# A change to a kernel

A Trainium2 kernel in raw Bass. Each change is traced through the code before it is run; then its result is given, and at the end why.

## The inputs

The reference program's inputs, by name, type and shape:

~~~text
x: float32 [1250, 768]
src: int32 [21250]
dst: int32 [21250]
edge_weight1: float32 [21250, 1]
L0_gnn_W_ah: float32 [768, 768]
L0_gnn_b_ah: float32 [768]
L0_gnn_W0: float32 [768, 768]
L0_gnn_a_src0: float32 [4, 192]
L0_gnn_a_dst0: float32 [4, 192]
L0_gnn_b0: float32 [768]
L0_gnn_W1: float32 [768, 768]
L0_gnn_a_src1: float32 [4, 192]
L0_gnn_a_dst1: float32 [4, 192]
L0_gnn_b1: float32 [768]
L0_gnn_W2: float32 [768, 768]
L0_gnn_a_src2: float32 [4, 192]
L0_gnn_a_dst2: float32 [4, 192]
L0_gnn_b2: float32 [768]
L0_gnn_W_out: float32 [2304, 768]
L0_gnn_b_out: float32 [768]
L0_mix_w_qkv: float32 [2304, 768]
L0_mix_w_proj: float32 [768, 768]
L0_mix_b_proj: float32 [768]
L0_mix_proj_mat: float32 [256, 64]
L0_ffn_switch_w: float32 [768, 8]
L0_ffn_switch_b: float32 [8]
L0_ffn_w1: float32 [8, 768, 384]
L0_ffn_b1: float32 [8, 384]
L0_ffn_w2: float32 [8, 384, 768]
L0_ffn_b2: float32 [8, 768]
~~~

## The kernel

This version passes the check below. Parts that the changes do not touch are left out, as marked.

~~~python
import itertools
from contextlib import ExitStack
import concourse.bass as bass
from concourse import mybir
ALU = mybir.AluOpType
ACT = mybir.ActivationFunctionType
AX = mybir.AxisListType
F32 = mybir.dt.float32
BF16 = mybir.dt.bfloat16
I32 = mybir.dt.int32
U32 = mybir.dt.uint32
U16 = mybir.dt.uint16
N, D, E = 1250, 768, 21250
P = 128
NT = -(-N // P)
KD = D // 128
LAYERS, GH, GC = 3, 4, 192
LH = LAYERS * GH
# ... lines 19 to 21 left out
HEADS, HD, FEATS = 12, 64, 256
# ... lines 23 to 27 left out
RATIO = FEATS ** -0.5
# ... lines 29 to 33 left out
EP = 125
CHUNKS = E // EP
TABLES = 2
# ... lines 37 to 42 left out
TURN = 32
WIDE = D + 8
BIG = 3e38
# ... lines 46 to 52 stand in the diff
ITEMS = 2 * SPLITS
HROWS = D // 2
# ... lines 55 to 62 left out
def rows(t):
    return min(P, N - t * P)
def at(t):
    return slice(t * P, t * P + rows(t))
# ... lines 67 to 72 stand in the diff
    for i in range(n + max(lag for lag, _ in stages)):
        for lag, stage in stages:
            if 0 <= i - lag < n:
                yield from stage(i - lag)
        for _ in range(ticks):
            yield None
def paced(*tracks):
    live = [[iter(steps), rate, 0.0] for steps, rate in tracks]
    while live:
        for track in list(live):
            track[2] += track[1]
            while track[2] >= 1:
                track[2] -= 1
                for step in track[0]:
                    if step is None:
                        break
                    yield step
                else:
                    live.remove(track)
# ... lines 92 to 104 stand in the diff
                yield "a_in", l + 1
            if 0 <= t - 2 < KD and l + 1 < LAYERS:
                yield "w_part", KD * (l + 1) + t - 2
            if l + 1 == LAYERS:
                if 0 <= t - 1 < KD:
                    yield "w_load", 24 + t - 1
                if 0 <= t - 2 < KD:
                    yield "w_split", 24 + t - 2
            yield "h", NT * l + t
            yield None
    yield "as_rows", 0
    yield None
def key_steps():
    for i in range(GROUPS):
        if i == 0:
            yield "keys_turn", 0
        if i + 1 < GROUPS:
            yield "keys_turn", i + 1
        yield "same", i
# ... lines 124 to 150 stand in the diff
        for half in range(2):
            yield "v", 2 * t + half
            yield None
        if t >= NT - 2:
            yield "w_load", 30 + t - NT + 2
# ... lines 156 to 209 left out
def attention_steps(done):
    def edge_z(i):
# ... lines 212 to 216 left out
    def of_half(name):
        def stage(i):
# ... lines 219 to 232 left out
def mix_steps(done):
# ... lines 234 to 240 left out
    def of(*names):
        def stage(n):
# ... lines 243 to 247 left out
    def of_two(name):
        def stage(n):
# ... lines 250 to 275 left out
def row_block(block):
    def whole(*names):
        def stage(i):
# ... lines 279 to 358 left out
class Waits:
    def __init__(self, engine, signals):
        self.engine, self.signals, self.passed = engine, signals, {}
    def wait_ge(self, name, value):
        if self.passed.get(name, 0) < value:
# ... lines 364 to 370 stand in the diff
tab_in0 tab_in1 counted count_copied count_turned absent_in ab_in0 ab_in1 edge_max shift_v shift_turned
shift_out node_bias node_out0 node_out1 mix_bias_in x_biased b1_in bo_in switch_in w1_in0
w1_in1 w1_in2 w1_in3 w1_in4 w2_in0 w2_in1 w2_in2 w2_in3 w2_in4 b2_in0 b2_in1 b2_in2 mixed_in0 mixed_in1 x2 x2_norm
x2_root xf_ready f_hi route_v route_exp rank_turned rank_rows ranks beat slotted rows_out map_mm mapped own own_out base_in0 base_in1 base_in2 base_in3 ended slots_in0 slots_in1
slots_in2 slots_in3 slots_turned slots_hi slots_lo gelu out2_mm expert_row expert_out0 expert_out1 expert_out2
expert_out3 iotas iota_f keys_turned ident_half k_in0
# ... lines 377 to 383 stand in the diff
    "row_in1": ("w_in1", 224), "x_again0": ("a_in1", 32), "x_again1": ("w_in2", 224), "mixed_out0": ("h_out0", 160),
    "mixed_out1": ("h_out1", 160),
    "dash_mm": ("x1_mm", 18), "out_mm": ("h_mm", 60), "row_turned": ("turned", 20), "row_mm": ("v_mm", 20),
    "gather_mm": ("qk_mm", 36), "acc_done": ("norm_mm", 36), "feat_used": ("top_mm", 60),
    "f_turned": ("count_turned", 20), "logit_mm": ("as_turned", 10), "hid_mm": ("asd_in", 30),
    "mix_exp": ("x1_relu", 18), "edge_exp": ("h_hi", 30), "acc_copied": ("qk_hi", 36), "att_scaled": ("x1_hi", 18),
    "out_hi": ("w_hi", 42), "row_hi": ("turned_hi", 20), "context_in": ("count_copied", 10), "edge_w": ("x1_lo", 18),
    "q_max": ("turned_lo", 20), "q_feat": ("qk_lo", 36), "out_lo": ("w_lo", 42),
    "row_lo": ("xn_ready", 10), "node_inv": ("wa_sum", 36), "att_inv": ("k_max", 60), "row_sum": ("h_set", 6),
}
def program(nc, x, src_rows, dst_rows, src_cols, dst_cols, W_ah, b_ah, Wg, a_src, a_dst, bg, W_out, b_out,
            wT_qkv, wT_proj, b_proj, projT, switch_w, switch_b, w1, b1_cols, w2, b2, out):
    ctx = ExitStack()
    with ctx:
        T, V, A, G = nc.tensor, nc.vector, nc.scalar, nc.gpsimd
        sem = {name: ctx.enter_context(nc.semaphore(name)) for name in SIGNALS}
        sem.update({name: sem[first] for name, (first, _) in TAKEN_OVER.items()})
# ... lines 401 to 403 left out
        tables = [dram(f"table{i}", (N * N + EP, 1), U16) for i in range(TABLES)]
# ... lines 405 to 415 left out
        cursor = [base]
        def size(shape, dt):
            n = {F32: 4, BF16: 2, I32: 4, U32: 4, U16: 2}[dt]
            for s in shape[1:]:
                n *= s
            return -(-n // 32) * 32
        def put(name, shape, dt=F32):
            t = nc.alloc_sbuf_tensor_at(name, shape, dt, offset=cursor[0])
            cursor[0] += size(shape, dt)
            return t
        r_zero = cursor[0] + 512
        ident, zero, ones, halves = put("ident", [128, 128]), put("zero", [128, D]), put("ones", [128, 128]), put("halves", [128, 2])
        asd = put("asd", [P, NT, 8 * LAYERS])
        r_spent = cursor[0]
        as_low = put("as_low", [P, NT, LH])
        diag, k_shift = put("diag", [P, 2, NT, HEADS]), put("k_shift", [P, NT, HEADS])
        feats = [put(f"feats_{p}", [128, 2 * FEATS], BF16) for p in ("hi", "lo")]
        m_col, eps = put("m_col", [P, LH, NT]), put("eps", [P, 1])
# ... lines 434 to 437 left out
        cursor[0] = over
# ... lines 439 to 443 left out
        place, amount16 = put("place", [EP, CHUNKS], U32), put("amount16", [EP, CHUNKS], U16)
        spare_i, spare = put("spare_i", [EP, 1], I32), put("spare", [EP, 1])
        assert cursor[0] <= after_count
        cursor[0] = over
# ... lines 448 to 461 left out
        assert cursor[0] <= after_count
# ... lines 463 to 469 stand in the diff
        assert cursor[0] <= r_b
        cursor[0] = r_a
        absent = put("absent", [P, NT, N], BF16)
        att1 = put("att1", [P, NT, 128])
        assert cursor[0] <= r_b
        cursor[0] = r_a
# ... lines 476 to 479 left out
        cursor[0] = r_a
# ... lines 481 to 483 left out
        cursor[0] = r_b
# ... lines 485 to 487 left out
        cursor[0] = r_b
        base_row = [put(f"base_row{i}", [P, D]) for i in range(4)]
        cursor[0] = r_b
        xnT = [put(f"xnT_{p}", [128, KD, N], BF16) for p in ("hi", "lo")]
        assert cursor[0] <= r_c
        cursor[0] = r_b
# ... lines 494 to 498 left out
        cursor[0] = r_b
# ... lines 500 to 503 left out
        cursor[0] = r_c
        wg = [[put(f"wg{i}_{p}", [128, KD, WIDE], BF16) for p in ("hi", "lo")] for i in range(2)]
        r_d = cursor[0]
        cursor[0] = r_c
# ... lines 508 to 512 left out
        cursor[0] = r_c
# ... lines 514 to 516 left out
        cursor[0] = r_c
# ... lines 518 to 522 left out
        cursor[0] = r_c
# ... lines 524 to 526 left out
        cursor[0] = r_c
# ... lines 528 to 530 left out
        cursor[0] = r_d
        stage = [put(f"stage{i}", [128, WIDE]) for i in range(3)]
        r5 = cursor[0]
        xn = [put(f"xn{i}", [P, D]) for i in range(2)]
# ... lines 535 to 538 left out
        stats = put("stats1", [P, NT, 16])
        after = cursor[0]
        cursor[0] = r5
# ... lines 542 to 547 left out
        r_e = max(after, cursor[0])
        cursor[0] = r_d
        sT_low = put("sT_low", [128, KD // 2, SLOTS])
        after_features = cursor[0]
        cursor[0] = r_d
        w_o.insert(0, [put(f"w_o0_{p}", [128, KD, D], BF16) for p in ("hi", "lo")])
        assert cursor[0] <= after_features
        cursor[0] = r_d
# ... lines 556 to 561 left out
        cursor[0] = r_d
# ... lines 563 to 566 left out
        cursor[0] = r_d
# ... lines 568 to 573 left out
        cursor[0] = after_features
        hb1 = put("hb1", [P, NT, HW])
        rb1 = [put(f"shift_b1{j}", [P, N]) for j in range(2)]
        assert cursor[0] <= r_e
        cursor[0] = r_e
# ... lines 579 to 584 stand in the diff
        cursor[0] = after_features
        w1s.append(put("w1_1", [128, KD, F]))
        w2s.append(put("w2_1", [128, KF, D]))
# ... lines 588 to 591 left out
        cursor[0] = r_f
        att = [put("att0", [P, NT, 128]), att1]
        cursor[0] = r_f
        st2 = [put(f"st2_{i}", [128, D]) for i in range(2)]
        shift = put("shift", [P, NT, TURN])
        shift_t = put("shift_t", [P, NT, TURN])
        mz, ms = put("mz", [P, NT, GH]), put("ms", [P, NT, GH])
        r_g = cursor[0]
        ab = [put(f"ab{i}", [P, N]) for i in range(2)]
# ... lines 601 to 606 stand in the diff
        orow = [put(f"orow{i}", [128, D]) for i in range(2)]
        assert cursor[0] <= r_g
        cursor[0] = r_turned
        orow += [put(f"orow{i}", [128, D]) for i in (2, 3)]
        cursor[0] = r_g
        bo = put("bo", [P, D])
        cursor[0] = r_g
# ... lines 614 to 616 left out
        cursor[0] = r_spent
        hT = [put(f"hT{i}", [128, KF, CAP]) for i in range(2)]
        assert cursor[0] <= over
        cursor[0] = r_zero
        sr.append(put("sr3", [P, D]))
        identP = ident[0:P, 0:P]
        half_bank = [b[:, :].bitcast(BF16) for b in bank]
        def ident_of(t):
            return ident[0:rows(t), 0:rows(t)]
# ... lines 626 to 631 stand in the diff
            if j < 24:
                l, k = divmod(j - 6, KD)
                return Wg[l][k * 128:(k + 1) * 128, :]
            if j < 30:
                k = j - 24
                return wT_qkv[k * 128:(k + 1) * 128, 2 * D:3 * D]
            n = j - 30
            c = (1 - n % 2) * D + (n // 2) * 128
            return wT_qkv[:, c:c + 128].rearrange("(k p) c -> p k c", p=128)
# ... lines 641 to 647 stand in the diff
            if j < 30:
                return buf[:, 0:D], [w[:, j - 24, :] for w in wv]
            return buf[:, 0:D].rearrange("p (k c) -> p k c", k=KD), [w[:, :, :] for w in wq[(j - 30) % 2]]
        def out_from(jj):
            block, k = divmod(jj, KD)
# ... lines 653 to 681 left out
        def tensor_program(engine):
# ... lines 683 to 687 left out
            def keys_turn(i):
                pe.wait_ge("pool_set", 2)
                pe.wait_ge("keys", 1)
                pe.wait_ge("same_key", KEYS_TURNED * (i - 1))
# ... lines 692 to 696 left out
            def turn(t):
                R = rows(t)
                pe.wait_ge("pool_set", 2)
                pe.wait_ge("xn_ready", t + 1)
                for g in range(2):
                    i = 2 * t + g
                    pe.wait_ge("turned_lo", i - 1)
                    for k in range(3):
                        kk = 3 * g + k
                        ins = T.transpose(bank[6 + i % 2][:, k * P:k * P + R], xn[t % 2][0:R, kk * 128:(kk + 1) * 128],
# ... lines 707 to 716 stand in the diff
                    ins = three(bank[n % 4][:, 0:c1 - c0], [w[:, k, ms] for w in wg[0]],
                                [v[:, k, c0:c1] for v in xnT], k == 0, k == KD - 1)
                ins.then_inc(sem["x1_mm"], 1)
            def h(i):
                l, t = divmod(i, NT)
                R = rows(t)
                pe.wait_ge("x1_lo", NC * KD)
                for half in range(2):
                    n = 2 * i + half
                    r = NC * KD + n
                    if n < 4:
                        pe.wait_ge("x1_relu", r - 3)
# ... lines 729 to 734 left out
                    for k in range(KD):
                        pe.wait_ge("w_lo", KD * (l + 1) + k + 1)
# ... lines 737 to 758 left out
            def qk(m, part):
                n = m // NC
                c0, c1 = chunk(m)
# ... lines 762 to 771 left out
            def norms(m):
                c0, c1 = chunk(m)
# ... lines 774 to 811 left out
            def gather(i):
                lh, half, pair = item(i)
                H = i // SPLITS
# ... lines 815 to 980 left out
            mine = dict(keys_turn=keys_turn, turn=turn, x1=x1, h=h, as_rows=as_rows_, v=v, qk=qk, norms=norms, k_top=k_top, top_turn=top_turn, top_spread=top_spread,
# ... lines 982 to 984 left out
            for name, *where in ORDER:
                if name in mine:
                    mine[name](*where)
        def vector_program(engine):
# ... lines 989 to 995 stand in the diff
            def keys(_):
                ve.wait_ge("edge_cols_in", 32)
                V.scalar_tensor_tensor(key_c[:, :], cols[0][:, :], float(N), cols[1][:, :], ALU.mult,
# ... lines 999 to 1018 stand in the diff
                V.reciprocal(r, u).then_inc(sem["ln_stat"], 1)
                ve.wait_ge("ln_stat", n + 2)
                V.tensor_tensor(u, v, r, ALU.mult).then_inc(sem["ln_stat"], 1)
                ve.wait_ge("ln_stat", n + 3)
                V.tensor_tensor(u, u, r, ALU.mult).then_inc(sem["ln_stat"], 1)
                ve.wait_ge("ln_stat", n + 4)
# ... lines 1025 to 1036 stand in the diff
                    i = 2 * t + g
                    ks = slice(3 * g, 3 * g + 3)
                    ps = bank[6 + i % 2][:, 0:3 * P].rearrange("p (k n) -> p k n", k=3)[:, :, 0:R]
                    ve.wait_ge("turned_hi", i + 1)
# ... lines 1041 to 1050 stand in the diff
                    ve.wait_ge("h_set", i + 1)
                    V.memset(b[:, :, GC:GC + 1], 1.0).then_inc(sem["h_set"], 1)
            def w_part(p):
                l, k = divmod(p, KD)
                j = 6 + p
                buf = stage[j % 3]
                ve.wait_ge(f"w_in{j % 3}", 16 * (j // 3 + 1))
                ve.wait_ge(f"a_in{l % 2}", 32 * (l // 2 + 1))
                for s in range(2):
                    n = 2 * p + s
                    ve.wait_ge("wa_sum", n - 1)
                    for hh in range(GH):
                        hs = slice(hh * GC, (hh + 1) * GC)
                        c = D + 4 * s + hh
                        ins = V.tensor_tensor_reduce(out=wa_tmp[n % 2][:, hs], in0=buf[:, hs],
                                                     in1=a_row[l % 2][s][:, hs], scale=1.0, scalar=0.0, op0=ALU.mult,
                                                     op1=ALU.add, accum_out=buf[:, c:c + 1])
# ... lines 1068 to 1074 stand in the diff
                                ALU.subtract).then_inc(sem["x1_lo"], 1)
            def h(i):
                l, t = divmod(i, NT)
# ... lines 1078 to 1081 left out
                ve.wait_ge("h_set", 6)
# ... lines 1083 to 1085 left out
                V.tensor_copy(asd[0:R, t, 8 * l:8 * l + 8], b[0:R, HROWS:HROWS + 8]).then_inc(sem["asd_in"], 1)
            def as_rows_(_):
                for t in range(NT):
                    R = rows(t)
                    ve.wait_ge("as_turned", t + 1)
                    V.tensor_copy(as_row_sb[:, at(t)], bank[6 + t % 2][0:8 * LAYERS, 0:R]).then_inc(sem["as_row"], 1)
                ve.wait_ge("asd_in", NT * LAYERS)
                for l in range(LAYERS):
                    V.tensor_scalar(as_low[:, :, 4 * l:4 * l + 4], asd[:, :, 8 * l:8 * l + 4], SLOPE - 1.0, None,
                                    ALU.mult).then_inc(sem["as_low_in"], 1)
            def same_(i):
                ve.wait_ge("keys", 2)
                ve.wait_ge("keys_turned", i + 1)
                for c in range(KEYS_TURNED * i, min(KEYS_TURNED * (i + 1), CHUNKS)):
                    j = c % KEYS_TURNED
                    ve.wait_ge("same_key", c - 1)
                    V.scalar_tensor_tensor(same[c % 2][:, :], bank[4 + i % 2][0:EP, j * EP:(j + 1) * EP],
                                           key_c[:, c:c + 1], later[:, :], ALU.is_equal, ALU.mult,
                                           accum_out=amount[:, c:c + 1]).then_inc(sem["same_key"], 1)
            def place_(q):
                cs = slice(q * CP, min((q + 1) * CP, CHUNKS))
                ve.wait_ge("same_key", cs.stop)
                V.tensor_scalar(moved[:, cs], key_c[:, cs], spare[:, 0:1], None, ALU.subtract).then_inc(sem["keys"], 1)
                V.scalar_tensor_tensor(amount16[:, cs], amount[:, cs], LATER, amount[:, cs], ALU.is_lt, ALU.mult)
                ve.wait_ge("keys", 2 + 2 * q + 1)
                V.scalar_tensor_tensor(moved[:, cs], amount[:, cs], LATER, moved[:, cs], ALU.is_lt,
                                       ALU.mult).then_inc(sem["keys"], 1)
                ve.wait_ge("keys", 2 + 2 * q + 2)
                V.tensor_scalar(place[:, cs], moved[:, cs], spare[:, 0:1], None, ALU.add).then_inc(sem["placed"], 1)
# ... lines 1115 to 1124 left out
            def qk_split(m):
                c0, c1 = chunk(m)
# ... lines 1127 to 1130 left out
            def norms(m):
                n = m // NC
                which, pair = 1 - n % 2, n // 2
                c0, c1 = chunk(m)
                t0 = c0 // P
# ... lines 1136 to 1177 left out
            def edge_max(i):
# ... lines 1179 to 1183 left out
                V.tensor_tensor_reduce(out=junk[0:R, :], in0=ab[lh % 2][0:R, :], in1=absent[0:R, t, :],
                                       scale=1.0, scalar=-BIG, op0=ALU.add, op1=ALU.max,
# ... lines 1186 to 1206 left out
            def edge_z(i):
# ... lines 1208 to 1220 left out
                ins.then_inc(sem["edge_z"], 1)
# ... lines 1222 to 1228 left out
            def finish(H):
# ... lines 1230 to 1309 left out
            def new_x(t):
                R = rows(t)
                st = stats3[0:R, t, :]
# ... lines 1313 to 1391 left out
            def ranked(_):
# ... lines 1393 to 1415 left out
                for a, of_token in enumerate((idx[:, :], pm[:, 1, :])):
                    V.tensor_tensor(in_tile[:, :, a * SLOT_TILES:(a + 1) * SLOT_TILES], on_tile[:, :, :],
                                    of_token.unsqueeze(2).broadcast_to([P, NT, SLOT_TILES]),
                                    ALU.mult).then_inc(sem["slotted"], 1)
                V.tensor_tensor(pm[:, 5, :], pm[:, 4, :], pm[:, 1, :], ALU.mult).then_inc(sem["slotted"], 1)
                ve.wait_ge("slotted", 11)
                V.tensor_tensor(pm[:, 6, :], pm[:, 1, :], pm[:, 5, :], ALU.subtract).then_inc(sem["slotted"], 1)
# ... lines 1423 to 1440 left out
            def expert_out(e):
                ve.wait_ge(f"b2_in{e % 3}", 16 * (e // 3 + 1))
                for part, (r0, r1) in enumerate(PARTS):
# ... lines 1444 to 1452 left out
                    ve.wait_ge("expert_row", 2 * j + 2)
                    ve.wait_ge(f"base_in{j % 4}", 16 * (j // 4 + 1))
# ... lines 1455 to 1461 stand in the diff
                        x_bias=x_bias, row_split=row_split, row_add=row_add,
                        expert_setup=expert_setup, new_x=new_x, new_norm=new_norm, logits=logits, route=route,
                        rank=rank, ranked=ranked, mapped=mapped, own=own_, slots_turn=slots_turn,
                        expert_out=expert_out)
            for name, *where in ORDER:
                if name in mine:
                    mine[name](*where)
        def scalar_program(engine):
            se = Waits(engine, sem)
# ... lines 1471 to 1480 stand in the diff
                    i = 2 * t + g
                    se.wait_ge("turned", i + 1)
                    A.activation(xnT[0][:, 3 * g:3 * g + 3, at(t)],
                                 bank[6 + i % 2][:, 0:3 * P].rearrange("p (k n) -> p k n", k=3)[:, :, 0:R],
                                 ACT.Copy).then_inc(sem["turned_hi"], 1)
            def w_split(j):
                buf, parts = w_views(j)
                se.wait_ge(f"w_in{j % 3}", 16 * (j // 3 + 1))
                if 24 <= j < 30:
                    se.wait_ge("h_mm", 2 * NT * (LAYERS - 1))
                if j >= 32:
                    se.wait_ge("qk_mm", NC * (j - 31))
                if j == 30:
                    se.wait_ge("feats_hi", 1)
                A.activation(parts[0], buf, ACT.Copy).then_inc(sem["w_hi"], 1)
            def w_part(p):
                l = p // KD
                buf, parts = w_views(6 + p)
                if l == 1:
                    se.wait_ge("x1_mm", NC * KD)
                if l == 2:
                    se.wait_ge("h_mm", 2 * NT)
# ... lines 1503 to 1509 stand in the diff
                se.wait_ge("x1_mm", n + 1)
                se.wait_ge("x1_lo", n - 1)
                A.activation(f, bank[n % 4][:, 0:c1 - c0], ACT.Relu, bias=b_col[:, m:m + 1]).then_inc(sem["x1_relu"], 1)
                se.wait_ge("x1_relu", n + 1)
                A.activation(x1T[0][:, m, c0:c1], f, ACT.Copy).then_inc(sem["x1_hi"], 1)
            def h(i):
                l, t = divmod(i, NT)
                R = rows(t)
                se.wait_ge("h_set", 6)
# ... lines 1519 to 1524 left out
            def feats_in(_):
                se.wait_ge("feats_in", 32)
                A.activation(feats[0][:, :], pf[:, :], ACT.Copy).then_inc(sem["feats_hi"], 1)
# ... lines 1528 to 1537 left out
            def qk_split(m):
                n = m // NC
                c0, c1 = chunk(m)
# ... lines 1541 to 1543 left out
                A.activation(sq[m % 3][:, 0:c1 - c0], b, ACT.Square).then_inc(sem["qk_square"], 1)
# ... lines 1545 to 1577 left out
            def exps(pair, kind, t):
# ... lines 1579 to 1586 left out
                for hh in range(2):
                    bias = (k_shift[0:R, t, 2 * pair + hh:2 * pair + hh + 1] if kind == "k"
# ... lines 1589 to 1608 left out
            def context_(pair):
                se.wait_ge("feat_used", dash_of(pair, "k", NT - 1) + 1)
                se.wait_ge("out_mm", NT * pair)
                A.activation(context[:, :, :, :],
                             bank[7][:, 0:MT * 2 * (HD + 1)].rearrange("p (m h d) -> p m h d", m=MT, h=2), ACT.Copy,
                             scale=RATIO * RATIO).then_inc(sem["context_in"], 1)
# ... lines 1615 to 1642 left out
            def new_norm(t):
                se.wait_ge("x2_norm", 6 * t + 1)
                A.activation(stats3[:, t, 15:16], stats3[:, t, 13:14], ACT.Sqrt).then_inc(sem["x2_root"], 1)
# ... lines 1646 to 1653 left out
            def route(t):
                R = rows(t)
                se.wait_ge("route_v", ROUTE_STEPS * t + 3)
                A.activation(ex[0:R, t, :], ex[0:R, t, :], ACT.Exp).then_inc(sem["route_exp"], 1)
# ... lines 1658 to 1670 left out
            def hidden(e):
                se.wait_ge("b1_in", 16)
                se.wait_ge("out2_mm", 4 * (e - 1))
                for f in range(KF):
                    i = KF * e + f
# ... lines 1676 to 1682 stand in the diff
                        slots_turn=slots_turn, hidden=hidden)
            for name, *where in ORDER:
                if name in mine:
                    mine[name](*where)
        def gpsimd_program(engine):
            ge = Waits(engine, sem)
            G.memset(ident[:, :], 0.0).then_inc(sem["pool_set"], 1)
            ge.wait_ge("pool_set", 1)
            G.affine_select(out=ident[:, :], in_=ident[:, :], compare_op=ALU.not_equal, fill=1.0, base=0,
                            pattern=[[-1, 128]], channel_multiplier=1).then_inc(sem["pool_set"], 1)
            G.memset(later[:, :], 1.0).then_inc(sem["pool_set"], 1)
            ge.wait_ge("pool_set", 3)
            G.affine_select(out=later[:, :], in_=later[:, :], compare_op=ALU.is_ge, fill=LATER, base=0,
# ... lines 1696 to 1710 stand in the diff
                                pattern=[[0, 1]], channel_multiplier=-1).then_inc(sem["pool_set"], 1)
# ... lines 1712 to 1717 stand in the diff
                for c in range(q * CP, min((q + 1) * CP, CHUNKS)):
                    i = c % TABLES
                    ge.wait_ge(f"scatter{i}", 16 * (c // TABLES))
                    G.indirect_dma_start(tables[i], bass.IndirectOffsetOnAxis(place[:, c:c + 1], axis=0),
                                         amount16[:, c:c + 1], None, compute_op=ALU.add).then_inc(sem[f"scatter{i}"], 16)
            def finish(H):
                lh, half = divmod(H, 2)
                nb = node[half]
                ge.wait_ge(f"bg_in{lh % 2}", 16 * (lh // 2 + 1))
                ge.wait_ge("node_inv", 2 * H + 2)
# ... lines 1728 to 1733 left out
                ge.wait_ge("node_scaled", H + 1)
# ... lines 1735 to 1739 left out
            def expert_setup(_):
                ge.wait_ge("node_out0", 16 * LH)
                ge.wait_ge("node_out1", 32 * LH)
                G.iota(iota8i[:, :], pattern=[[1, EXPERTS]], base=0, channel_multiplier=0).then_inc(sem["iotas"], 1)
                G.iota(idx_i[:, :], pattern=[[P, NT]], base=0, channel_multiplier=1).then_inc(sem["iotas"], 1)
                G.iota(iota_i[:, :], pattern=[[1, WIDEST]], base=0, channel_multiplier=0).then_inc(sem["iotas"], 1)
                G.memset(earlier[:, :], 1.0).then_inc(sem["pool_set"], 1)
                ge.wait_ge("pool_set", 9)
                G.affine_select(out=earlier[:, :], in_=earlier[:, :], compare_op=ALU.is_gt, fill=0.0, base=0,
                                pattern=[[-1, P]], channel_multiplier=1).then_inc(sem["pool_set"], 1)
            def slots_in(j):
                n = slots_of(j)[2]
                ge.wait_ge("rows_out", 32 * NT)
                ge.wait_ge("mapped", 1)
                ge.wait_ge("slots_turned", 2 * (j - 3))
# ... lines 1755 to 1757 left out
            def base_in(j):
                n = slots_of(j)[2]
                ge.wait_ge("own_out", 16 * NT)
                ge.wait_ge("ended", j - 3)
# ... lines 1762 to 1764 left out
            def expert_out(e):
                for j in range(2 * e, 2 * e + 2):
                    n = slots_of(j)[2]
                    ge.wait_ge("mapped", 2)
                    ge.wait_ge("ended", j + 1)
# ... lines 1770 to 1776 stand in the diff
                    mine[name](*where)
        def sync_program(engine):
            sy = Waits(engine, sem)
            S = nc.sync
# ... lines 1781 to 1792 stand in the diff
                    if ahead < KD * LAYERS:
                        w_load(6 + ahead)
            def a_in(l):
                sy.wait_ge("wa_sum", 2 * KD * (l - 1))
                for s, d in enumerate((a_src, a_dst)):
                    S.dma_start(a_row[l % 2][s][:, :],
                                d[l].rearrange("h c -> (h c)").partition_broadcast(128)).then_inc(sem[f"a_in{l % 2}"], 16)
            def h(i):
# ... lines 1801 to 1803 left out
                S.dma_start(h_rows[l, at(t), :, :], h_out[i % 3][0:rows(t), :, :]).then_inc(sem[f"h_out{i % 3}"], 16)
# ... lines 1805 to 1819 left out
            def qk_store(n):
                sy.wait_ge("qk_lo", NC * (n + 1))
                S.dma_start(qk_rows[1 - n % 2, n // 2], qk_out[n % 2][:, :, :]).then_inc(sem[f"qk_out{n % 2}"], 16)
            def count_(t):
                R = rows(t)
                sy.wait_ge("h_mm", 2 * NT * LAYERS)
                sy.wait_ge("scatter0", 16 * (CHUNKS - CHUNKS // TABLES))
                sy.wait_ge("scatter1", 16 * (CHUNKS // TABLES))
# ... lines 1828 to 1850 left out
            def head_in(lh):
# ... lines 1852 to 1863 left out
                full, rest = by_tiles(h_rows[l, :, hh, :], 0, NT)
                S.dma_start(hb[lh % 2][:, 0:FULL, :], full).then_inc(sem[f"h_in{lh % 2}"], 16)
                S.dma_start(hb[lh % 2][0:LAST, FULL, :], rest).then_inc(sem[f"h_in{lh % 2}"], 16)
            def finish(H):
                lh, half = divmod(H, 2)
                sy.wait_ge("node_bias", H + 1)
                full, rest = by_tiles(node_rows[:, lh * GC:(lh + 1) * GC], HALF * half, HALF * (half + 1))
# ... lines 1871 to 1874 left out
            def pair_in(pair):
# ... lines 1876 to 1887 left out
                full, rest = by_tiles(v_rows[pair], 0, NT)
# ... lines 1889 to 1894 left out
            def divide(pair, b):
                if b == SPLITS - 1:
                    sy.wait_ge("att_scaled", SPLITS * (pair + 1))
                    full, rest = by_tiles(attn_rows[:, pair * 128:(pair + 1) * 128], 0, NT)
# ... lines 1899 to 1925 left out
            def x_in2(u):
# ... lines 1927 to 1976 left out
            mine = dict(edges_in=edges_in, x_in=x_in, w_load=w_load, w_part=w_part, a_in=a_in, h=h, as_rows=as_rows_,
# ... lines 1978 to 2028 left out
~~~

## The check

Each version is built for the chip and then run in the instruction-level simulator with its race detector on. The run must end, and the outputs must be finite and agree with the reference within bounds. A version can fail by a data race, a semaphore race, a deadlock, NaN or inf, wrong values, a read of memory that it has not written, or a refusal by the build. The simulator fills memory that was never written with NaN and refuses most reads of bytes that still belong to an earlier tile. The race detector takes semaphore waits and drains, with what follows from them, as order. Queue order serves between TensorE's matmuls and transposes, except in the row-tile case below; on another engine it does not order a compute instruction's write after an earlier compute instruction's read, whatever the distance. It also counts as data races, when nothing orders them, two engines on one PSUM bank and 32-partition quadrant, reads included; two matmuls from different row tiles of one tiling mode into one bank and quadrant; and two Pool instructions in which different Q7 cores both read or both write the same 16 partitions, the cores being counted from each operand's start partition. A wait on an engine's compute instruction covers its earlier compute instructions. Most reads of SBUF or PSUM bytes last written under another tensor's name are refused, padding included.

## Change 1, to the kernel above

~~~diff
--- before.py
+++ after.py
@@ -46,7 +46,8 @@
 LATER = 1024.0
 COLS = [(c, min(c + 4 * P, N)) for c in range(0, N, 4 * P)]
 NC = len(COLS)
-BATCH = NT // 2
+BATCHES = ((0, 2), (2, 5), (5, 8), (8, 10))
+NEAR = 4
 HALF = NT // 2
 HN = HALF * P
 SPLITS = NT // 2
@@ -67,6 +68,10 @@
 def alike(t0, t1):
     full = [t for t in range(t0, t1) if rows(t) == P]
     return ([(t0, t0 + len(full), P)] if full else []) + [(t, t + 1, rows(t)) for t in range(t0 + len(full), t1)]
+def norm_count(b):
+    return sum(2 * (t1 - t0) + 7 for t0, t1 in BATCHES[:b])
+def batch_of(t):
+    return next(b for b, (t0, t1) in enumerate(BATCHES) if t0 <= t < t1)
 def halves_of(d):
     return [(h, slice(h * d // 2, (h + 1) * d // 2)) for h in range(2)]
 def in_step(stages, n, ticks=1):
@@ -92,13 +97,13 @@
                     break
         yield None
 def first_nodes():
-    for m in range(KD):
-        if m == 0:
+    for n in range(KD * NC):
+        if n == 0:
             yield "a_in", 0
-        yield "w_part", m
-        for c in range(NC):
-            yield "x1", NC * m + c
-            yield None
+        yield "x1", n
+        if n % NC == NC - 1:
+            yield "w_part", n // NC
+        yield None
     for l in range(LAYERS):
         for t in range(NT):
             if t == 0 and l + 1 < LAYERS:
@@ -124,27 +129,32 @@
         if i % 2 or i == GROUPS - 1:
             yield "place", i // 2
         yield None
-def first_order():
-    yield "x_in", 0
-    for j in range(3):
-        yield "w_load", j
-    yield "edges_in", 0
-    yield "ln_stats", 0
+def first_tiles():
+    yield from (("ln_tile", 0), ("ln_tile", 1), ("ln_root", 0), ("ln_tile", 2))
+    stats = {0: (("ln_tile", 3), ("ln_tile", 4), ("ln_root", 1)), 1: (("ln_tile", 5),), 2: (("ln_tile", 6),),
+             3: (("ln_tile", 7), ("ln_root", 2)), 4: (("ln_tile", 8),), 5: (("ln_tile", 9), ("ln_root", 3))}
     for t in range(NT + 1):
         if t < NT:
             yield "norm", t
-        if t == 0:
-            yield "ln_stats", 1
         if t:
             yield "turn", t - 1
-        if 2 <= t < 5:
-            yield "w_split", t - 2
-            yield "w_load", t + 1
-    for j in range(3, KD):
-        yield "w_split", j
+        for j in {0: (0, 1), 1: (2, 3), 2: (4, 5)}.get(t, ()):
+            yield "w_split", j
+        yield from stats.get(t, ())
+        yield None
     yield "keys", 0
     yield "h_set", 0
-    yield from paced((first_nodes(), 1), (key_steps(), 1))
+def first_order():
+    yield "x_in", 0
+    yield "w_first", 0
+    yield "edges_in", 0
+    tiles = first_tiles()
+    for _ in range(NEAR + 1):
+        for step in tiles:
+            if step is None:
+                break
+            yield step
+    yield from paced((first_nodes(), 1), (itertools.chain(tiles, key_steps()), 1))
 def projection_steps(done):
     yield "feats_in", 0
     for t in range(NT):
@@ -364,7 +374,7 @@
             self.engine.wait_ge(self.signals[name], TAKEN_OVER[name][1] + value if name in TAKEN_OVER else value)
             self.passed[name] = value
 SIGNALS = """
-set_up pool_set keys edge_cols_in bias_col_in x_in0 x_in1 table_zero same_key placed scatter0 scatter1 ln_stat ln_root
+set_up pool_set keys edge_cols_in bias_col_in x_in0 x_in1 x_in2 x_in3 table_zero same_key placed scatter0 scatter1 ln_stat ln_root
 xn_ready turned turned_hi turned_lo w_in0 w_in1 w_in2 w_hi w_lo a_in0 a_in1 wa_sum x1_mm x1_relu x1_hi x1_lo h_set
 h_mm h_hi asd_in h_out0 h_out1 h_out2 as_turned as_row as_rows_out as_low_in feats_zero feats_in feats_hi feats_lo
 v_set v_mm v_copy v_out0 v_out1 qk_mm qk_square qk_hi qk_lo norm_mm diag_in qk_out0 qk_out1 top_mm k_max top_v top_pe
@@ -377,7 +387,7 @@
 k_in1 h_in0 h_in1 k_feat edge_z node_scaled
 """.split()
 TAKEN_OVER = {
-    "shift_in0": ("x_in0", 80), "shift_in1": ("x_in1", 80),
+    "shift_in0": ("x_in0", 32), "shift_in1": ("x_in1", 48),
     "bg_in0": ("a_in0", 64), "bg_in1": ("bias_col_in", 16), "v_in0": ("edge_cols_in", 32),
     "v_in1": ("feats_in", 32), "q_in0": ("v_out0", 80), "q_in1": ("v_out1", 80), "att_out0": ("qk_out0", 96),
     "att_out1": ("qk_out1", 96), "out_in0": ("tab_in0", 160), "out_in1": ("tab_in1", 160), "row_in0": ("w_in0", 224),
@@ -463,7 +473,8 @@
         cursor[0] = at_logits
         iota_i = put("iota_i", [P, WIDEST], I32)
         r_a = cursor[0] = after_count
-        xs = put("xs", [P, NT, D])
+        xs = [put("xs0", [P, NEAR, D])]
+        cursor[0] = r_a + size([P, NT, D], F32)
         r_b = cursor[0]
         cursor[0] = r_a
         x1T = [put(f"x1T_{p}", [128, KD, N], BF16) for p in ("hi", "lo")]
@@ -579,6 +590,9 @@
         h_out = [put(f"h_row{i}", [P, GH, HW]) for i in range(3)]
         r_f = cursor[0]
         cursor[0] = r_e
+        w_first = [put(f"w_first{i}", [128, D]) for i in range(3)]
+        assert cursor[0] <= r_f
+        cursor[0] = r_e
         hb = [put("hb0", [P, NT, HW]), hb1]
         bgh = [put(f"bgh{i}", [P, GC]) for i in range(2)]
         assert cursor[0] <= r_f
@@ -601,6 +615,9 @@
         rb = [[put(f"shift_b0{j}", [P, N]) for j in range(2)], rb1]
         after = cursor[0]
         assert cursor[0] <= 229368
+        cursor[0] = r_f
+        xs.append(put("xs1", [P, NT - NEAR, D]))
+        r_bias = cursor[0]
         cursor[0] = r_f
         as_row_sb = put("as_row", [8 * LAYERS, N])
         cursor[0] = r_f
@@ -626,6 +643,8 @@
         def by_tiles(d, t0, t1):
             t1 = min(t1, FULL)
             return d[t0 * P:t1 * P, :].rearrange("(t p) c -> p t c", p=P), d[FULL * P:N, :]
+        def x_tile(t):
+            return xs[0][:, t, :] if t < NEAR else xs[1][:, t - NEAR, :]
         def w_from(j):
             if j < 6:
                 return W_ah[j * 128:(j + 1) * 128, :]
@@ -641,7 +660,7 @@
         def w_views(j):
             buf = stage[j % 3]
             if j < 6:
-                return buf[:, 0:D], [w[:, j, 0:D] for w in wg[0]]
+                return (buf if j < 3 else w_first[j - 3])[:, 0:D], [w[:, j, 0:D] for w in wg[0]]
             if j < 24:
                 l, k = divmod(j - 6, KD)
                 return buf[:, :], [w[:, k, :] for w in wg[(l + 1) % 2]]
@@ -707,10 +726,10 @@
                                           ident_of(t))
                     ins.then_inc(sem["turned"], 1)
             def x1(n):
-                m, c = divmod(n, NC)
+                c, m = divmod(n, KD)
                 c0, c1 = COLS[c]
                 ms = slice(m * 128, (m + 1) * 128)
-                pe.wait_ge("turned_lo", 2 * NT)
+                pe.wait_ge("turned_lo", 2 * -(-c1 // P))
                 pe.wait_ge("x1_relu", n - 3)
                 for k in range(KD):
                     pe.wait_ge("w_lo", k + 1)
@@ -989,7 +1008,7 @@
             ve = Waits(engine, sem)
             V.memset(zero[:, :], 0.0).then_inc(sem["set_up"], 1)
             V.memset(ones[:, :], 1.0).then_inc(sem["set_up"], 1)
-            for rest in (asd, diag, m_col, shift):
+            for rest in (asd, diag, m_col):
                 V.memset(rest[:], 0.0)
             V.memset(eps[:, :], EPS)
             V.memset(stats[:, :, :], 1.0).then_inc(sem["set_up"], 1)
@@ -999,20 +1018,21 @@
                                        ALU.add).then_inc(sem["keys"], 1)
                 ve.wait_ge("pool_set", 5)
                 V.tensor_copy(spare[:, :], spare_i[:, :]).then_inc(sem["keys"], 1)
-            def ln_stats(b):
+            def ln_tile(t):
+                R = rows(t)
+                b = batch_of(t)
+                st = stats[0:R, t, :]
+                n = norm_count(b) + 2 * (t - BATCHES[b][0])
                 ve.wait_ge("set_up", 3)
-                ve.wait_ge(f"x_in{b}", 16 * BATCH)
-                for t in range(b * BATCH, (b + 1) * BATCH):
-                    R = rows(t)
-                    st = stats[0:R, t, :]
-                    V.bn_stats(st[:, 0:6], xs[0:R, t, 0:D // 2])
-                    V.bn_stats(st[:, 6:12], xs[0:R, t, D // 2:D]).then_inc(sem["ln_stat"], 1)
-                    n = 16 * b + 2 * (t - b * BATCH)
-                    ve.wait_ge("ln_stat", n + 1)
-                    V.bn_aggr(st[:, 12:14], st[:, 0:12]).then_inc(sem["ln_stat"], 1)
-                bs = slice(b * BATCH, (b + 1) * BATCH)
-                v, r, u = stats[:, bs, 13], stats[:, bs, 14], stats[:, bs, 15]
-                n = 16 * b + 2 * BATCH
+                ve.wait_ge(f"x_in{b}", 16 * (BATCHES[b][1] - BATCHES[b][0]))
+                V.bn_stats(st[:, 0:6], x_tile(t)[0:R, 0:D // 2])
+                V.bn_stats(st[:, 6:12], x_tile(t)[0:R, D // 2:D]).then_inc(sem["ln_stat"], 1)
+                ve.wait_ge("ln_stat", n + 1)
+                V.bn_aggr(st[:, 12:14], st[:, 0:12]).then_inc(sem["ln_stat"], 1)
+            def ln_root(b):
+                bs = slice(*BATCHES[b])
+                mean, v, r, u = (stats[:, bs, i] for i in (12, 13, 14, 15))
+                n = norm_count(b) + 2 * (bs.stop - bs.start)
                 ve.wait_ge("ln_stat", n)
                 V.tensor_scalar(v, v, LN_EPS, None, ALU.add).then_inc(sem["ln_stat"], 1)
                 ve.wait_ge("ln_root", b + 1)
@@ -1025,12 +1045,8 @@
                 V.tensor_scalar(u, u, -0.5, 1.5, ALU.mult, ALU.add).then_inc(sem["ln_stat"], 1)
                 ve.wait_ge("ln_stat", n + 5)
                 V.tensor_tensor(r, r, u, ALU.mult).then_inc(sem["ln_stat"], 1)
-            def norm(t):
-                R = rows(t)
-                ve.wait_ge("ln_stat", 16 * (t // BATCH + 1))
-                ve.wait_ge("turned", 2 * (t - 1))
-                V.tensor_scalar(xn[t % 2][0:R, :], xs[0:R, t, :], stats[0:R, t, 12:13], stats[0:R, t, 14:15],
-                                ALU.subtract, ALU.mult).then_inc(sem["xn_ready"], 1)
+                ve.wait_ge("ln_stat", n + 6)
+                V.scalar_tensor_tensor(mean, mean, -1.0, r, ALU.mult, ALU.mult).then_inc(sem["ln_stat"], 1)
             def turn(t):
                 R = rows(t)
                 for g in range(2):
@@ -1041,10 +1057,15 @@
                     V.tensor_tensor(xnT[1][:, ks, at(t)], ps, xnT[0][:, ks, at(t)],
                                     ALU.subtract).then_inc(sem["turned_lo"], 1)
             def w_split(j):
+                if j < KD:
+                    return
                 buf, parts = w_views(j)
+                ve.wait_ge("w_lo", KD)
                 ve.wait_ge("w_hi", j + 1)
                 V.tensor_tensor(parts[1], buf, parts[0], ALU.subtract).then_inc(sem["w_lo"], 1)
             def h_set(_):
+                ve.wait_ge("w_lo", KD)
+                V.memset(shift[:, :, :], 0.0)
                 for b in h_out:
                     V.memset(b[:, :, :], 0.0).then_inc(sem["h_set"], 1)
                 for i, b in enumerate(h_out):
@@ -1068,7 +1089,7 @@
                     ins.then_inc(sem["wa_sum"], 1)
                 w_split(j)
             def x1(n):
-                m, c = divmod(n, NC)
+                c, m = divmod(n, KD)
                 c0, c1 = COLS[c]
                 ve.wait_ge("x1_hi", n + 1)
                 V.tensor_tensor(x1T[1][:, m, c0:c1], x1f[n % 2][:, 0:c1 - c0], x1T[0][:, m, c0:c1],
@@ -1455,7 +1476,7 @@
                     ve.wait_ge("mapped", 3)
                     V.scalar_tensor_tensor(orow[o][0:n, :], orow[o][0:n, :], gate[0:n, j:j + 1], base_row[j % 4][0:n, :],
                                            ALU.mult, ALU.add).then_inc(sem["ended"], 1)
-            mine = dict(edge_z=edge_z, keys=keys, ln_stats=ln_stats, norm=norm, turn=turn, w_split=w_split, h_set=h_set,
+            mine = dict(edge_z=edge_z, keys=keys, ln_tile=ln_tile, ln_root=ln_root, turn=turn, w_split=w_split, h_set=h_set,
                         w_part=w_part, x1=x1, h=h, as_rows=as_rows_, same=same_, place=place_, feats_in=feats_in, qk_split=qk_split, norms=norms,
                         k_top=k_top, top_max=top_max, top_turn=top_turn, top_spread=top_spread, count=count_, absent=absent_, edge_max=edge_max, shifts=shifts, weigh=weigh,
                         finish=finish, q_exp=q_exp, divide=divide, out_split=out_split,
@@ -1471,10 +1492,19 @@
             def keys(_):
                 se.wait_ge("pool_set", 2)
                 A.activation(ident16[:, :], ident[:, :], ACT.Copy).then_inc(sem["ident_half"], 1)
-            def ln_stats(b):
-                bs = slice(b * BATCH, (b + 1) * BATCH)
-                se.wait_ge("ln_stat", 16 * b + 2 * BATCH + 1)
+            def w_first_(_):
+                for j in range(KD):
+                    A.dma_start(w_views(j)[0], w_from(j)).then_inc(sem[f"w_in{j % 3}"], 16)
+            def ln_root(b):
+                bs = slice(*BATCHES[b])
+                se.wait_ge("ln_stat", norm_count(b) + 2 * (bs.stop - bs.start) + 1)
                 A.activation(stats[:, bs, 15], stats[:, bs, 13], ACT.Sqrt).then_inc(sem["ln_root"], 1)
+            def norm(t):
+                R = rows(t)
+                se.wait_ge("ln_stat", norm_count(batch_of(t) + 1))
+                se.wait_ge("turned", 2 * (t - 1))
+                A.activation(xn[t % 2][0:R, :], x_tile(t)[0:R, :], ACT.Identity, bias=stats[0:R, t, 12:13],
+                             scale=stats[0:R, t, 14:15]).then_inc(sem["xn_ready"], 1)
             def turn(t):
                 R = rows(t)
                 for g in range(2):
@@ -1503,7 +1533,7 @@
                 se.wait_ge("wa_sum", 2 * p + 2)
                 A.activation(parts[0], buf, ACT.Copy).then_inc(sem["w_hi"], 1)
             def x1(n):
-                m, c = divmod(n, NC)
+                c, m = divmod(n, KD)
                 c0, c1 = COLS[c]
                 f = x1f[n % 2][:, 0:c1 - c0]
                 se.wait_ge("bias_col_in", 16)
@@ -1676,7 +1706,8 @@
                     se.wait_ge("hid_mm", i + 1)
                     A.activation(hT[e % 2][:, f, :], bank[i % 2][:, 0:CAP], ACT.Gelu,
                                  bias=b1c[:, e, f:f + 1]).then_inc(sem["gelu"], 1)
-            mine = dict(keys=keys, ln_stats=ln_stats, turn=turn, w_split=w_split, w_part=w_part, x1=x1, h=h,
+            mine = dict(keys=keys, w_first=w_first_, ln_root=ln_root, norm=norm, turn=turn, w_split=w_split,
+                        w_part=w_part, x1=x1, h=h,
                         feats_in=feats_in, v=v, qk_split=qk_split, count=count_, edge_exp=edge_exp, evict=evict, k_exp=k_exp,
                         q_exp=q_exp, q_feat=q_feat, context=context_, divide=divide, out_split=out_split,
                         row_split=row_split, new_norm=new_norm, f_turn=f_turn, route=route, rank_turn=rank_turn,
@@ -1696,15 +1727,6 @@
                             pattern=[[1, EP]], channel_multiplier=-1).then_inc(sem["pool_set"], 1)
             G.iota(spare_i[:, :], pattern=[[0, 1]], base=N * N, channel_multiplier=1).then_inc(sem["pool_set"], 1)
             def edges_in(_):
-                ge.wait_ge("set_up", 1)
-                for b in range(2):
-                    ge.wait_ge(f"x_in{b}", 16 * BATCH)
-                none = zero[:, :].bitcast(U16)
-                for table in tables:
-                    G.dma_start(table[0:N * N, :].rearrange("(p t n) o -> p t (n o)", p=EP, n=N),
-                                none[0:EP, 0:N].unsqueeze(1).broadcast_to([EP, N // EP, N])
-                                ).then_inc(sem["table_zero"], 16)
-                    G.dma_start(table[N * N:, :], none[0:EP, 0:1]).then_inc(sem["table_zero"], 16)
                 G.memset(halves[:, :], 1.0).then_inc(sem["pool_set"], 1)
                 ge.wait_ge("pool_set", 6)
                 G.affine_select(out=halves[:, 0:1], in_=halves[:, 0:1], compare_op=ALU.is_ge, fill=0.0, base=63,
@@ -1712,6 +1734,11 @@
                 ge.wait_ge("pool_set", 7)
                 G.affine_select(out=halves[:, 1:2], in_=halves[:, 1:2], compare_op=ALU.is_ge, fill=0.0, base=-64,
                                 pattern=[[0, 1]], channel_multiplier=1).then_inc(sem["pool_set"], 1)
+            def w_split(j):
+                if j < KD:
+                    buf, parts = w_views(j)
+                    ge.wait_ge("w_hi", j + 1)
+                    G.tensor_tensor(parts[1], buf, parts[0], ALU.subtract).then_inc(sem["w_lo"], 1)
             def place_(q):
                 ge.wait_ge("table_zero", 32 * TABLES)
                 ge.wait_ge("placed", q + 1)
@@ -1770,7 +1797,7 @@
                     G.indirect_dma_start(out, bass.IndirectOffsetOnAxis(to_row[0:n, j:j + 1], axis=0),
                                          orow[j % OUT_ROWS][0:n, :], None, bounds_check=N - 1, oob_is_err=False
                                          ).then_inc(sem[f"expert_out{j % OUT_ROWS}"], 16)
-            mine = dict(edges_in=edges_in, place=place_, finish=finish,
+            mine = dict(edges_in=edges_in, w_split=w_split, place=place_, finish=finish,
                         expert_setup=expert_setup, slots_in=slots_in, base_in=base_in, expert_out=expert_out)
             for name, *where in ORDER:
                 if name in mine:
@@ -1781,12 +1808,21 @@
             def edges_in(_):
                 for i, d in enumerate((src_cols, dst_cols)):
                     S.dma_start(cols[i][:, :], d).then_inc(sem["edge_cols_in"], 16)
+                sy.wait_ge("set_up", 1)
+                for b, (t0, t1) in enumerate(BATCHES):
+                    sy.wait_ge(f"x_in{b}", 16 * (t1 - t0))
+                none = zero[:, :].bitcast(U16)
+                for table in tables:
+                    S.dma_start(table[0:N * N, :].rearrange("(p t n) o -> p t (n o)", p=EP, n=N),
+                                none[0:EP, 0:N].unsqueeze(1).broadcast_to([EP, N // EP, N])
+                                ).then_inc(sem["table_zero"], 16)
+                    S.dma_start(table[N * N:, :], none[0:EP, 0:1]).then_inc(sem["table_zero"], 16)
             def x_in(_):
                 for t in range(NT):
-                    S.dma_start(xs[0:rows(t), t, :], x[at(t), :]).then_inc(sem[f"x_in{t // BATCH}"], 16)
+                    S.dma_start(x_tile(t)[0:rows(t), :], x[at(t), :]).then_inc(sem[f"x_in{batch_of(t)}"], 16)
                 S.dma_start(b_col[:, :], b_ah).then_inc(sem["bias_col_in"], 16)
             def w_load(j):
-                sy.wait_ge("w_lo", j - 2)
+                sy.wait_ge("w_lo", j - 5 if j < 9 else j - 2)
                 S.dma_start(w_views(j)[0] if j >= 24 else stage[j % 3][:, 0:D], w_from(j)).then_inc(sem[f"w_in{j % 3}"], 16)
             def w_part(p):
                 for ahead in (range(3) if p == 0 else (p + 2,)):
~~~

### Trace

1. The diff in order.
- Constants: `BATCHES`, `NEAR = 4` and `norm_count` replace `BATCH`.
- `first_nodes` issues `x1` chunk-major, `w_part` every third trip. `first_tiles` and `first_order` interleave the LayerNorm with x1.
- Signals gain `x_in2 x_in3`; the `shift_in` bases become 32 and 48.
- SBUF: `xs` splits into `xs0` at r_a and `xs1` at r_f; `w_first` (three [128, D]) sits at r_e under `h_out`.
- `w_views` for j = 3..5 uses `w_first`.
- PE, Vector and Scalar `x1` swap the divmod; PE waits per chunk on `turned_lo`.
- Vector: `shift` memset moves to `h_set`; `ln_stats` becomes `ln_tile`/`ln_root`; `norm` moves to Scalar; early `w_split` subtraction moves to Pool.
- Scalar: `w_first_` issues six weight DMAs.
- Table zeroing moves from Pool to SP; SP `w_load` waits change.

2. LayerNorm counts. A batch makes 2 increments per tile, then v, reciprocal, u, u, u, r and mean: 7. Batch 0 has 4 + 7 = 11, batch 1 6 + 7 = 13, so `norm_count` is 0, 11, 24, 37, 48. For tile 2, n = 11 and `ln_stat >= 12` precedes `bn_aggr`. For root 0, n = 4: Scalar waits 5 before Sqrt, and the mean waits n + 6 = 10, after the last `r`. Scalar `norm(t)` waits 11, 24, 37 or 48. The mean becomes -mean·r and Identity gives x·r - mean·r, the same value. The counts close.

3. Does the order of stages deadlock? Root 1 is issued at t = 0, before `norm` 2; root 2 at t = 3, before `norm` 5; root 3 at t = 5, before `norm` 8. `norm(1)` waits `turned >= 0`; `norm(2)` waits 2, which `turn` 0 supplies on an earlier trip. x1(0) waits `turned_lo >= 8`, and turns 0..3 come in the first five trips. x1(6) waits 16, given by turn 7 at t = 8, the fourth paced trip, ahead of x1(6) at the seventh. x1(12) waits 20, given at the sixth. No cycle appears.

4. Do x tiles collide with reused memory? `xs0` is 4 × 3072 = 12288 bytes under x1T hi (6 × 1250 × 2 = 15000). The first write to x1T follows PE's wait on turns 0..3, hence after norms 0..3 read `xs0`. `xs1` is 18432 bytes at r_f, over `shift`. The memset of `shift` now follows Vector's turn 9, which waited `turned_hi >= 20`; Scalar's later turns cover its norms, and the `bn_stats` reads fed those norms through `ln_stat`. `as_row_sb` comes later still. These close.

5. Is `w_first` overwritten by `h_out` too early? `h_set` waits `w_lo >= 6`, and Pool subtracts only after `w_hi >= j + 1`, so both readers of `w_first` are done. Three × 3072 = 9216 bytes stay below r_f by the assert. On Pool, `G.tensor_tensor` uses only SBUF operands, all starting at partition 0, so each core keeps its own 16 partitions and no PSUM is touched. Vector's later `w_split` waits `w_lo >= 6` before adding, so Pool's and Vector's increments of `w_lo` do not mix.

6. Table zeroing on SP: `sy.wait_ge("set_up", 1)` orders the read of `zero`, and each table posts 32 on `table_zero`; Pool `place_` waits `32 * TABLES` = 64, the whole total, so the order of the four DMAs is immaterial. `x_in{b}` is awaited at 32, 48, 48, 32, each the whole of its batch. The taken-over `shift_in0` and `shift_in1` bases equal those totals. These close.

7. Weight DMAs: `for j in range(KD): A.dma_start(w_views(j)[0], w_from(j)).then_inc(sem[f"w_in{j % 3}"], 16)`. No wait stands between them. j = 0 and j = 3 both raise `w_in0` by 16, 1 and 4 raise `w_in1`, 2 and 5 raise `w_in2`. Scalar `w_split(0)` then does `se.wait_ge("w_in0", 16)` and reads stage0. Can something other than DMA 0 meet that 16? Yes: DMA 3 into `w_first[0]` is already in flight, and a mixture of engine completions can reach 16 while stage0 is not fully loaded.

8. Does queue order save this? Both are issued from the Scalar queue, but the Trainium skill's page on DMA says that completion is not FIFO per issuing engine, and that two DMAs in flight sharing one semaphore can pass a wait before the first has landed; it asks for one semaphore per in-flight slot. The waits of Scalar's earlier instructions, `ln_root` and `norm`, concern x tiles and `ln_stat` only, so no wait covers DMA 0. The suspicion stands.

9. How did the earlier code order the pair? There `w_load(3)` waited `w_lo >= 1`, which followed the split of j = 0, so `w_in0` was already past 16 before the next DMA increased it. That wait is gone for j = 3..5.

10. A second instance: SP's `w_load(6)` waits `w_lo >= j - 5` = 1, so it may be issued after split 0 while DMA 3 is still unfinished. It also adds 16 to `w_in0`. Scalar `w_split(3)` waits 32, which 0 and 6 together could reach without 3. Its write target stage0 is safe, since Pool's first `w_lo` shows that split 0 was read; only the semaphore count is ambiguous.

11. Weighing. LayerNorm, memory reuse, x1 order and table zeroing close on their printed waits. The six early weight DMAs share three semaphores in unordered pairs, and the intermediate threshold 16 is awaited. That holds on every schedule as a structural fault, whichever DMA actually lands first; the read of stage0 left unordered is its consequence. The forecast is a semaphore race reported at `w_in0`.

Verdict before the run: it fails with a semaphore race (chance of passing: 8 in 100).

### Result

The version failed with a semaphore race.

~~~text
SemaphoreRace: Activation (I-13150) waits for semaphore $120 w_in0 >= 16, which can be met by Activation (I-13139) (incremented it to 16) and also by Activation (I-13142) (incremented it to 32): on hardware the wait may pass after either.
~~~

## Trying a fix

Steps 7 and 10 found this: I-13139 and I-13142 are DMAs 0 and 3 in `w_first_`, both raising `w_in0`. DMA 3 must follow the wait for 16; `w_load(6)` must follow both completions. The `w_in1` and `w_in2` pairs need the same.

~~~diff
--- before.py
+++ after.py
@@ -1494,5 +1494,5 @@
                 A.activation(ident16[:, :], ident[:, :], ACT.Copy).then_inc(sem["ident_half"], 1)
             def w_first_(_):
-                for j in range(KD):
+                for j in range(3):
                     A.dma_start(w_views(j)[0], w_from(j)).then_inc(sem[f"w_in{j % 3}"], 16)
             def ln_root(b):
@@ -1517,4 +1517,6 @@
                 buf, parts = w_views(j)
                 se.wait_ge(f"w_in{j % 3}", 16 * (j // 3 + 1))
+                if j < 3:
+                    A.dma_start(w_views(j + 3)[0], w_from(j + 3)).then_inc(sem[f"w_in{j}"], 16)
                 if 24 <= j < 30:
                     se.wait_ge("h_mm", 2 * NT * (LAYERS - 1))
@@ -1824,4 +1826,6 @@
             def w_load(j):
                 sy.wait_ge("w_lo", j - 5 if j < 9 else j - 2)
+                if 6 <= j < 9:
+                    sy.wait_ge(f"w_in{j % 3}", 32)
                 S.dma_start(w_views(j)[0] if j >= 24 else stage[j % 3][:, 0:D], w_from(j)).then_inc(sem[f"w_in{j % 3}"], 16)
             def w_part(p):
~~~

Each second load is now issued after Scalar's wait for 16, into a separate `w_first` buffer. Loads 6 to 8 follow the 32 that splits 3 to 5 count. Totals stay 224, and no space is added. SP depends on Scalar's splits 0 to 2, none of which waits for loads 6 to 8, so no cycle appears. What remains is a second fault in the reused memory or the new LayerNorm order. Chance of passing: 82 in 100.

The patched version passed the check.

The run confirms the patch as a whole in the simulator; it was not run on a chip, and neither the Scalar nor the SP hunk was tried alone. It cures the fault with more order than the buffers need: the six-load burst becomes three, and loads 6 to 8 also await loads 3 to 5. The two "must" clauses of the try are too strong. DMA 3 could instead follow DMA 0's completion, or have a semaphore of its own; with its own semaphore, `w_load(6)` would not have to follow DMA 3.

## Why change 1 failed

The rule is in the message and in the Trainium skill's DMA page: where two DMAs in flight share one semaphore, the later one's engine completions can fill a threshold meant for the earlier one. Among DMA increments, one that a wait does not count is safe only after that wait, or after the increments that it counts. Before the change, `sy.wait_ge("w_lo", j - 2)` supplied the first of these.

A chip could be harmed: that page reports stale data seen on trn2, in one test program, where two DMAs in flight shared one semaphore. Here stage0 could be split before it had fully landed; not run on a chip.

The trace in hindsight. The forecast was right. Step 7 decided it; step 8 ruled out Scalar queue order, and step 9 found the lost wait. Recounted and holding: `norm_count` 0, 11, 24, 37, 48; x1 waits 8, 16, 20; `w_first` 9216 bytes; `w_split(3)` waiting 32. Step 10's second instance was real in the failing code by the printed lines, though the message named only the first. Step 10 was wrong to call stage0 safe as the target of DMA 6: Pool's first `w_lo` shows that split 0 had read stage0, but since DMA 3's engine completions could help fill the wait for 16, it does not show that DMA 0 had finished writing there. In the patched version SP waits for 32 before DMA 6, 7 or 8, so each comes after the increments that splits 3 to 5 count. The passing run supports steps 2 to 6 in the simulator only. Steps on memory rest partly on layout lines left out.

To carry over. When loads that were issued one after a consumer's wait become a burst, count the DMAs that can be in flight on each semaphore; an intermediate threshold needs one semaphore per load in flight, or the next load issued after the wait or after the increments that it counts.
